# A change to a kernel

A Trainium2 kernel in raw Bass. Each change is traced through the code before it is run; then its result is given, and at the end why.

## The inputs

From the reference program:

~~~python
kernel_name = 'mk_decoder_postln_d2_seqx_r4_c6d460'
~~~

The reference program's inputs, by name, type and shape:

~~~text
x: float32 [4, 512, 512]
ctx_1024: float32 [4, 512, 256]
L0_attn_q_w: float32 [512, 512]
L0_attn_q_b: float32 [512]
L0_attn_k_w: float32 [512, 512]
L0_attn_k_b: float32 [512]
L0_attn_v_w: float32 [512, 512]
L0_attn_v_b: float32 [512]
L0_attn_o_w: float32 [512, 512]
L0_attn_o_b: float32 [512]
L0_xattn_in_proj_w: float32 [512, 256]
L0_xattn_conv_w: float32 [512, 1, 4]
L0_xattn_conv_b: float32 [512]
L0_xattn_x_proj_w: float32 [48, 512]
L0_xattn_dt_proj_w: float32 [512, 16]
L0_xattn_dt_proj_b: float32 [512]
L0_xattn_A_log: float32 [512, 16]
L0_xattn_D: float32 [512]
L0_ffn_w_fc: float32 [1280, 512]
L0_ffn_w_proj: float32 [512, 1280]
L1_attn_weight_qkv: float32 [768, 512]
L1_attn_weight_proj: float32 [512, 512]
L1_xattn_Wq: float32 [512, 2048]
L1_xattn_Wk: float32 [256, 2048]
L1_xattn_Wv: float32 [256, 2048]
L1_xattn_Wo: float32 [2048, 512]
L1_xattn_gq: float32 [128]
L1_xattn_gk: float32 [128]
L1_ffn_lut: float32 [16]
L1_ffn_gate_idx: int32 [1376, 512]
L1_ffn_up_idx: int32 [1376, 512]
L1_ffn_down_idx: int32 [512, 1376]
~~~

## The kernel

This version passes the check below. Parts that the changes do not touch are left out, as marked.

~~~python
from contextlib import ExitStack
import numpy as np
import concourse.bass as bass
from concourse import mybir
F32 = mybir.dt.float32
F32R = mybir.dt.float32r
I32 = mybir.dt.int32
U32 = mybir.dt.uint32
ALU = mybir.AluOpType
ACT = mybir.ActivationFunctionType
AX = mybir.AxisListType
P = 128
B, S, D = 4, 512, 512
KD = D // P
NT = S // P
# ... lines 16 to 18 left out
HD = D // H0
DI, NST, DTR, KW = 512, 16, 16, 4
KI = DI // P
F0 = 1280
KF0 = F0 // P
# ... lines 24 to 32 left out
NIDX = 3 * D * F1
# ... lines 34 to 43 left out
START = 1
STORED0 = 16
def after(c, per, k):
    return c * per + k
def tiles(n, size=P):
    return [(k, k * size, min(size, n - k * size)) for k in range((n + size - 1) // size)]
class Space:
    def __init__(self, nc, at):
        self.nc, self.at = nc, at
    def __call__(self, name, shape, dt=F32):
        t = self.nc.alloc_sbuf_tensor_at(name, shape, dt, offset=self.at)
        size = 4
        for n in shape[1:]:
# ... lines 57 to 59 left out
def build(nc, io, stages=5):
# ... lines 61 to 65 left out
    kept = [nc.dram_tensor(f"x{n}_dram", [B, S, D], F32).ap() for n in range(1, 6)]
    with ExitStack() as ctx:
        sems = []
        def sem(name):
            sems.append(ctx.enter_context(nc.semaphore(name)))
            return sems[-1]
        bank = [ctx.enter_context(nc.psum_tensor(f"bank{i}", [P, 512], F32)) for i in range(8)]
        sb = Space(nc, 16512)
        ident = sb("ident", [P, P])
        ones = sb("ones", [P, P])
        blockmask = sb("blockmask", [P, P])
        hmask = sb("hmask", [P, 4, H0])
        hexp = sb("hexp", [H0, D])
        xc = sb("xc", [P, 2, NT, D])
        xT_at = sb.at
        xT = sb("xT", [P, KD, S])
        xo = sb("xo", [P, NT, D])
        rsum = sb("rsum", [P, 2, D])
# ... lines 84 to 101 left out
        a_done = sem("a_done")
# ... lines 103 to 133 left out
        def evicted4(*name):
            return START + A0[3] + TILES4[name] + 1
# ... lines 136 to 199 left out
        PER_A = [0, 4 + KF0, 16, len(TILES4) // B, 4 + KF1]
        RING = [2, 4, 4, 3, 4]
        PER_V = [0, 4, 4, 4 * XH + 4, KF1 + 4]
        PER_T = [8, 4, 4, 4, 4]
        A0, V0, T0 = ([sum(per[:n]) * B for n in range(6)] for per in (PER_A, PER_V, PER_T))
        A0 = [a + (1 if n >= 3 else 0) for n, a in enumerate(A0)]
# ... lines 206 to 210 left out
        def ln_first(dve, T, k, free, psum, x, scalar=None):
# ... lines 212 to 214 left out
            else:
                dve.scalar_tensor_tensor(rsum[:, k, :], psum, scalar, x, ALU.mult, ALU.add)\
# ... lines 217 to 228 left out
        def ln_pool_shift(pool, T, k, S):
# ... lines 230 to 232 left out
            pool.tensor_scalar(rstd[:, k, 2:3], mv[:, k, 0:1], rstd[:, k, 0:1], -1.0, ALU.mult, ALU.mult).then_inc(ln_shift, 1)
# ... lines 234 to 236 left out
        def ln_last(dve, T, k, dst):
            dve.wait_ge(ln_rstd, START + T + 1)
            dve.tensor_scalar(dst, rsum[:, k, :], mv[:, k, 0:1], rstd[:, k, 0:1],
                              ALU.subtract, ALU.mult).then_inc(ln_out, 1)
        s1 = Space(nc, shared_end)
        wq = s1("wq", [P, KD, D]); wk = s1("wk", [P, KD, D])
        wv = s1("wv", [P, KD, D]); wo = s1("wo", [P, KD, D])
# ... lines 244 to 247 left out
        rows = s1("rows", [6, D], F32R); pick = s1("pick", [6, 3, P], F32R); parts = s1("parts", [6, 4])
# ... lines 249 to 258 left out
        kp = s1("kp", [P, NT, D])
# ... lines 260 to 271 left out
        parts_set = sem("parts_set"); rows_hi = sem("rows_hi"); rows_ready = sem("rows_ready"); D_ready = sem("D_ready")
        conv_step = sem("conv_step"); u_ready = sem("u_ready")
        xdbl_copied = sem("xdbl_copied"); xdbl_stored = sem("xdbl_stored")
        b_loaded = [sem("b_loaded0"), sem("b_loaded1")]; c_loaded = [sem("c_loaded0"), sem("c_loaded1")]
        sp_e = sem("sp_e"); sp_p = sem("sp_p"); sp_s = sem("sp_s"); sp_l = sem("sp_l")
        sp_a = sem("sp_a"); dt_ready = sem("dt_ready"); du_ready = sem("du_ready")
        neg_ready = sem("neg_ready"); e_ready = sem("e_ready"); qk_ready = sem("qk_ready")
        kv_masked = sem("kv_masked"); z_ready = sem("z_ready")
        dA_ready = sem("dA_ready"); dBu_ready = sem("dBu_ready")
        scanned = sem("scanned"); hC_ready = sem("hC_ready"); y_added = sem("y_added")
        silu_ready = sem("silu_ready"); y_gated = sem("y_gated")
        NU = (NST // 2) * KI
        NW = NST // 2
        def unit_of(U):
            return U // KI, U % KI
        s2 = Space(nc, shared_end)
        w1 = s2("w1", [P, KD, F0]); w2 = s2("w2", [P, KF0, D])
        q2 = s2("q2", [P, KF0, D], F32R)
        q1 = s2("q1", [P, KD, F0], F32R)
        am = s2("am", [P, 2, 4])
        wabs = Space(nc, s2.at)("wabs", [P, KD * F0])
        hr = s2("hr", [P, 2, S]); h2 = s2("h2", [P, 2, S])
        x2_at = s2.at
        x_hi = s2("x_hi", [P, KD, S], F32R); x_lo = s2("x_lo", [P, KD, S], F32R)
        tneg = Space(nc, s2.at)("tneg", [P, KD * F0])
# ... lines 297 to 303 stand in the diff
        x_first = sem("x_first"); x2_loaded = sem("x2_loaded")
        qkv = s3("qkv", [P, 2, B, QKV])
        prod = s3("prod", [P, 2, KVH, QPK, HD])
        pv = s3("pv", [P, 2, KVH, QPK, HD])
        sc = s3("sc", [P, B * H0, B])
        smax = s3("smax", [P, B * H0]); ssum = s3("ssum", [P, B * H0])
        at3 = s3("at3", [P, B, D])
        at3T = s3("at3T", [P, KD, S])
        sce = s3("sce", [P, B * H0, B])
        pr_ready = sem("pr_ready"); sc_ready = sem("sc_ready")
        sm_max = sem("sm_max"); sm_sub = sem("sm_sub"); sm_exp = sem("sm_exp"); sm_sum = sem("sm_sum"); sm_one = sem("sm_one")
        p3_ready = sem("p3_ready"); at_first = sem("at_first"); pv_ready = sem("pv_ready"); at_added = sem("at_added")
        PAIRS = B * (B + 1) // 2
        ADDS = PAIRS - B
        def pairs_to(b):
            return b * (b + 1) // 2
        def adds_to(b):
            return b * (b - 1) // 2
        s4 = Space(nc, shared_end)
        oT = s4("oT", [P, XH, S]); woh = s4("woh", [P, 2, D])
        oT_end = s4.at
        s5w = Space(nc, oT_end)
        v4 = s4("v4", [P, 2, NT, 4 * XD])
        kt4 = s4("kt4", [P, NT, 4 * XD])
# ... lines 328 to 332 left out
        w_hi3 = Space(nc, s4.at)("w_hi3", [P, 2, D], F32R); w_lo3 = Space(nc, s4.at + 2 * 4 * D)("w_lo3", [P, 2, D], F32R)
# ... lines 334 to 345 left out
        wqkv = s3w("wqkv", [P, KD, QKV]); wpr = s3w("wpr", [P, KD, D])
# ... lines 347 to 369 left out
        wdn_lo = Space(nc, s5w.at)("wdn_lo", [P, KF1, D], F32R); wdn = s5w("wdn", [P, KF1, D])
        wg_hi = s5w("wg_hi", [P, KD, F1], F32R); wu_hi = s5w("wu_hi", [P, KD, F1], F32R)
        wdn_hi = s5w("wdn_hi", [P, KF1, D], F32R)
# ... lines 373 to 381 left out
        if max(s1.at, s5w.at, s4.at, s3w.at) > SBUF_END or s3.at > x2_at or x2_at + 4 * 2 * NT * D > early_at or s5.at > oT_end:
# ... lines 383 to 395 left out
        def _(sp):
# ... lines 397 to 416 left out
            for dst, name in ((qb, "q_b"), (cb, "conv_b"), (dtb, "dt_b"), (Dc, "D")):
# ... lines 418 to 449 left out
            if stages >= 2:
                sp.wait_ge(bank_full, START + USES["kv", B - 1, 0] + 1)
                sp.dma_start(w1[:], io["w_fc"].rearrange("(k p) n -> p k n", p=P)).then_inc(fc_loaded, 16)
                sp.wait_ge(ln_sum, START + after(B, 8, -4))
                weights(1, w2, io["w_proj"])
# ... lines 455 to 461 left out
            if stages >= 3:
# ... lines 463 to 471 left out
            if stages >= 4:
# ... lines 473 to 500 left out
                def back_wxq(c, hh):
                    if hh >= 2:
                        sp.wait_ge(a_done, evicted4(c, "q", hh - 2))
                    else:
                        sp.wait_ge(a_done, evicted4(c - 1, "q", XH + hh - 2))
                    sp.wait_ge(wxq_stored[hh % 2], START + 16 * (XH // 2))
                    sp.dma_start(wxq_s[:, hh % 2, :, :, :].rearrange("p e k n -> p (e k n)").bitcast(F32), wq_dram[hh, :, :]).then_inc(wxq_back[hh % 2], 16)
                def back_wxkv(c, g):
                    if g:
                        sp.wait_ge(a_done, max(evicted4(c, "v", g - 1, 3), evicted4(c, "k", g - 1, 3)))
                    else:
                        sp.wait_ge(a_done, evicted4(c - 1, "k", GROUPS - 1, 3))
# ... lines 513 to 537 left out
                for c in range(B):
                    for p in (c % 2,):
# ... lines 540 to 581 left out
                        if c == B - 1 and stages >= 5:
# ... lines 583 to 596 left out
            if stages >= 5:
                for c in range(1, B):
                    load_chunk(4, c, c % 2, rows_of)
            sp.wait_ge(stored, STORED0 + 16 * B * stages)
        @block.tensor
        def _(pe):
            def group(dst, pairs, inc=None):
                for k, (l, r) in enumerate(pairs):
                    m = pe.matmul(dst, l, r, start=(k == 0), stop=(k == len(pairs) - 1))
                if inc is not None:
                    m.then_inc(inc, 1)
            def a_bank(n, c, k):
                pe.wait_ge(a_done, START + A0[n] + after(c, PER_A[n], max(0, k + 1 - RING[n])))
                return bank[k % RING[n]]
            def a_ready(n, c, k):
                pe.wait_ge(a_done, START + A0[n] + after(c, PER_A[n], k + 1))
# ... lines 613 to 626 left out
            def in_project(c, et):
# ... lines 628 to 630 left out
                group(d[:, :], [(w_in[:, k, et * P:(et + 1) * P], ctxT[:, k, :]) for k in range(KC)], bank_full)
# ... lines 632 to 641 left out
            def queries(c, n):
                d = use("q", c, n)
                group(d[:, :], [(wq[:, k, n * P:(n + 1) * P], xT[:, k, :]) for k in range(KD)], bank_full)
            def keys(c, t):
                d = use("k", c, t)
                group(d[:, :], [(xT[:, k, t * P:(t + 1) * P], wk[:, k, :]) for k in range(KD)] + [(pick[:, 0, :], rows[:, :])], bank_full)
            def values(c, t):
# ... lines 649 to 651 left out
                group(d[:, :], [(xT[:, k, t * P:(t + 1) * P], wv[:, k, :]) for k in range(KD)] + [(pick[:, 1, :], rows[:, :])], bank_full)
            def in_xdbl(c):
                pe.wait_ge(u_ready, START + after(c, KI, KI))
                d = use("xdbl", c)
                group(d[0:DTR + 2 * NST, :], [(w_xp[:, k, :], u[:, k, :]) for k in range(KI)], bank_full)
            def in_dt(c, et):
                pe.wait_ge(xdbl_copied, START + c + 1)
                d = use("dt", c, et)
                group(d[:, :], [(w_dt[:, et * P:(et + 1) * P], xdbl[0:DTR, :])], bank_full)
            def keys_values(c, n, gs):
# ... lines 662 to 665 left out
                for a, g in enumerate(gs):
                    dst = d[:, a * (P + 2):(a + 1) * (P + 2)]
                    group(dst, [(kp[:, t, g * P:(g + 1) * P], va[:, t, g, :]) for t in range(NT)], bank_full if g in (2, 3) else None)
            def normalisers(c):
# ... lines 670 to 673 left out
                for t in range(NT):
                    group(d[:, t * H0:(t + 1) * H0], [(qp[:, g, t * P:(t + 1) * P], ksb[:, g, :]) for g in range(4)],
# ... lines 676 to 682 left out
            def spread(c, g):
# ... lines 684 to 686 left out
                group(d[:, :], [(hexp[:, g * P:(g + 1) * P], zr[:, :])], bank_full)
            def attend(c, g):
                d = use("at", c, g)
                group(d[:, :], [(kvb[:, g, :], qp[:, g, :])], bank_full)
            def project_out(c, t):
# ... lines 692 to 695 left out
                group(d[:, :], [(er[:, k // 2, k % 2, t * P:(t + 1) * P], wo[:, k, :]) for k in range(KD)] + [(pick[:, 2, :], rows[:, :])], bank_full)
# ... lines 697 to 763 left out
                            turn_x(c + 1, 3)
                    if U in (19, 20) and more:
                        in_dt(c + 1, 2 * U - 38)
                        in_dt(c + 1, 2 * U - 37)
                    if U in (21, 22):
                        spread(c, 2 * U - 42)
                        spread(c, 2 * U - 41)
                    if U in (23, 24):
                        attend(c, 2 * U - 46)
                        attend(c, 2 * U - 45)
                    if U in range(25, 29):
                        project_out(c, U - 25)
                    if U in range(29, 32) and more:
                        values(c + 1, U - 29)
                    w, et = unit_of(U)
                    G = c * NU + U
                    pe.wait_ge(hC_ready, START + G + 1)
                    pe.matmul(bank[4 + et][:, :], ident[:, :], h[:, G % HR, 0, :], start=False, stop=False)
                    pe.matmul(bank[4 + et][:, :], ident[:, :], h[:, G % HR, 1, :], start=False, stop=(w == NW - 1))\
                        .then_inc(y_added, 1)
            for t in range(NT):
                turn_gated(B - 1, t)
            if stages >= 2:
                def turn1(c):
                    turn(1, c, 0, xc[:, c % 2], x_loaded[c % 2], x_count(1, c // 2))
# ... lines 789 to 794 stand in the diff
                    for t in range(NT):
                        pe.wait_ge(ln_sum, START + T0[1] + after(c, 4, t + 1 - 4))
                        for f in range(KF0):
                            if t == 0:
                                pe.wait_ge(h_ready, START + after(c, KF0, f + 1))
# ... lines 800 to 816 stand in the diff
                def x_of2(c, b):
                    return xc[:, c, b, :] if c < 2 else x2[:, c - 2, b, :]
                def bank3(*name):
                    return a_bank(2, 0, TILES3[name])
                def ready3(*name):
                    a_ready(2, 0, TILES3[name])
                def turn2(c):
                    if c == 0:
                        pe.wait_ge(x_first, START + 16)
                    elif c == 1:
                        pe.wait_ge(x_loaded[1], START + x_count(2, 0))
                    else:
                        pe.wait_ge(x2_loaded, START + 32)
                    for k in range(KD):
                        d = bank3("x", c, k)
                        for b in range(B if c else B - 1):
                            m = pe.transpose(d[:, b * P:(b + 1) * P], x_of2(c, b)[:, k * P:(k + 1) * P], ident[:, :])
                        m.then_inc(a_full, 1)
                def turn_last2():
                    pe.wait_ge(ln_out, START + T0[1] + 4 * (B - 1) + 1)
                    d = bank3("xb", 0)
                    for k in range(KD):
                        m = pe.transpose(d[:, k * P:(k + 1) * P], xo[:, 0, k * P:(k + 1) * P], ident[:, :])
                    m.then_inc(a_full, 1)
                def project2(c, b):
# ... lines 842 to 845 left out
                    for n in range(2):
                        d = bank3("qkv", c, b, n)
                        group(d[:, 0:QKV // 2], [(xT[:, k, b * P:(b + 1) * P], wqkv[:, k, n * QKV // 2:(n + 1) * QKV // 2])
# ... lines 849 to 856 left out
                def out2(c, b):
                    ready3("at", c, b)
                    pe.wait_ge(ln_sum, START + T0[2] + after(c, 4, b + 1 - 4))
                    group(bank[4 + b][:, :], [(at3T[:, k, b * P:(b + 1) * P], wpr[:, k, :]) for k in range(KD)], v_full)
# ... lines 861 to 878 left out
            if stages >= 4:
# ... lines 880 to 886 left out
                def bank4(*name):
                    k = TILES4[name]
                    pe.wait_ge(a_done, START + A0[3] + max(0, k - 2))
# ... lines 890 to 898 left out
                def ready4(*name):
                    pe.wait_ge(a_done, evicted4(*name))
# ... lines 901 to 952 left out
                def query_squares(c, hh):
                    ready4(c, "q", hh)
                    pe.wait_ge(rq_raw, START + after(c, XH, hh))
                    for t in range(NT):
                        m = pe.matmul(bank[3][:, t:t + 1], sq[:, t * P:(t + 1) * P], ones[:, 0:1], start=True, stop=True)
# ... lines 958 to 974 left out
                def weighted(c, hh):
                    ready4(c, "pT", hh, NT - 1)
                    d = bank4(c, "o", hh)
                    group(d[:, :], [(v4[:, hh // 4 % 2, k, (hh % 4) * P:(hh % 4 + 1) * P], pT[:, k, :]) for k in range(NT)], a_full)
# ... lines 979 to 1004 left out
                for c in range(B):
# ... lines 1006 to 1030 left out
                    if c == B - 1:
                        ready4(c, "o", XH - 1)
                        if stages >= 5:
# ... lines 1034 to 1049 left out
            if stages >= 5:
                def three(c, dst, w_hi, w_lo, f0, fw, inc):
                    for k in range(KD):
                        pe.wait_ge(a_done, START + A0[4] + after(c, PER_A[4], k + 1))
# ... lines 1054 to 1059 left out
                def gate_up(c, f, f0, fw):
# ... lines 1061 to 1063 left out
                    if f >= 2:
                        pe.wait_ge(a_done, START + A0[4] + after(c, PER_A[4], 4 + f - 1))
# ... lines 1066 to 1085 left out
                for c in range(B):
# ... lines 1087 to 1090 left out
                    if c + 1 < B:
                        pe.wait_ge(a_done, START + A0[4] + after(c, PER_A[4], PER_A[4]))
# ... lines 1093 to 1096 left out
        def _(act):
            def filled(n, c, k):
                act.wait_ge(a_full, START + A0[n] + after(c, PER_A[n], k + 1))
                return bank[k % RING[n]]
            def bring(dst, src, **more):
                act.activation(dst, src, ACT.Copy, **more).then_inc(a_done, 1)
# ... lines 1103 to 1155 left out
            def last_gated(c, t):
                ln_last_act(act, 8 * c + 4 + t, t % 2, xo[:, t, :])
# ... lines 1158 to 1178 left out
            for c in range(B):
                more = c + 1 < B
                for U in range(NU):
# ... lines 1182 to 1184 left out
                    for n in range(2):
# ... lines 1186 to 1210 left out
                        else:
# ... lines 1212 to 1215 left out
                            if U == 3 and c:
                                last_gated(c - 1, 0)
                                last_gated(c - 1, 1)
                            if U == 5 and c:
                                last_gated(c - 1, 2)
                                last_gated(c - 1, 3)
# ... lines 1222 to 1252 left out
                                    gate_x1(c)
            if stages >= 2:
                act.wait_ge(y_added, START + after(B, NU, 0))
                act.wait_ge(fc_loaded, START + 16)
                act.activation(wabs[:, :], w1[:, :, :].rearrange("p k n -> p (k n)"), ACT.Abs, accum_out=am[:, 0, 0:1])\
                    .then_inc(abs_sum, 1)
                act.wait_ge(abs_sum, START + 1)
                act.wait_ge(stage_loaded[1], START + 16)
                act.activation(wabs[:, :], w2[:, :, :].rearrange("p k n -> p (k n)"), ACT.Abs, accum_out=am[:, 0, 1:2])\
                    .then_inc(abs_sum, 1)
                def x_rounded(c):
                    for k in range(KD):
                        d = filled(1, c, k)
                        bring(x_hi[:, k, :], d[:, :])
                act.wait_ge(abs_sum, START + 2)
                x_rounded(0)
                for c in range(B):
                    for p in (c % 2,):
                        def rounded(f):
                            act.wait_ge(h2_ready, START + after(c, KF0, f + 1))
                            act.activation(h_hi[:, f, :], h2[:, f % 2, :], ACT.Copy).then_inc(h_rounded, 1)
                        for f in range(KF0):
                            d = filled(1, c, 4 + f)
                            act.wait_ge(h2_ready, START + after(c, KF0, max(0, f - 1)))
# ... lines 1277 to 1282 stand in the diff
            if stages >= 3:
                act.wait_ge(a_full, START + A0[2])
                def filled3(*name):
                    return filled(2, 0, TILES3[name])
                def x_turned(c):
                    w = S if c else (B - 1) * P
                    for k in range(KD):
                        d = filled3("x", c, k)
                        bring(xT[:, k, 0:w], d[:, 0:w])
                def last_turned():
                    d = filled3("xb", 0)
                    bring(xT[:, :, (B - 1) * P:S], d[:, :].rearrange("p (k s) -> p k s", k=KD))
                def projected(c, b):
                    if c >= 2 and b == 0:
                        act.wait_ge(at_first, START + after(c - 1, B, 0))
                        act.wait_ge(at_added, START + after(c - 1, ADDS, 0))
                    for n in range(2):
                        d = filled3("qkv", c, b, n)
                        bring(qkv[:, c % 2, b, n * QKV // 2:(n + 1) * QKV // 2], d[:, 0:QKV // 2])
                def exps(c, b):
                    s = sce[:, b * H0:(b + 1) * H0, 0:b + 1]
                    act.wait_ge(sm_sub, START + after(c, B, b + 1))
                    act.activation(s, s, ACT.Exp, scale=float(HD) ** -0.5).then_inc(sm_exp, 1)
                def turned(c, b):
                    d = filled3("at", c, b)
# ... lines 1308 to 1317 left out
                for c in range(B):
# ... lines 1319 to 1323 left out
                    if c == B - 1 and stages >= 4:
# ... lines 1325 to 1342 left out
            if stages >= 4:
                act.wait_ge(stage_loaded[3], START + L0[3])
                for c in range(B):
                    for p in (c % 2,):
# ... lines 1347 to 1367 left out
                        def queries(c, hh):
                            d = got(c, "q", hh)
                            act.activation(sq[:, :], d, ACT.Square)
                            bring(q_hi[:, :], d)
                        def turned_keys(c, hh):
# ... lines 1373 to 1375 left out
                            act.wait_ge(a_done, evicted4(c, "kT", hh))
# ... lines 1377 to 1398 left out
                        def round_out(hh):
# ... lines 1400 to 1402 left out
                            act.wait_ge(a_done, evicted4(c, "o", hh))
# ... lines 1404 to 1462 left out
            if stages >= 5:
                act.wait_ge(a_done, START + A0[4])
# ... lines 1465 to 1474 left out
                def y_turned(c):
                    for k in range(KD):
                        act.wait_ge(a_full, START + A0[4] + after(c, PER_A[4], k + 1))
# ... lines 1478 to 1486 left out
                dn = wd[2, :].rearrange("(f d) -> f d", d=D)
# ... lines 1488 to 1490 left out
                for c in range(B):
                    for f, f0, fw in tiles(F1):
                        act.wait_ge(a_full, START + A0[4] + after(c, PER_A[4], 4 + f + 1))
                        act.wait_ge(h5_ready, START + after(c, KF1, max(0, f - 1)))
                        act.activation(sg[0:fw, f % 2, :], bank[f % 2][0:fw, :], ACT.Silu).then_inc(a_done, 1)
# ... lines 1496 to 1511 left out
        def _(dve):
# ... lines 1513 to 1526 left out
            dve.memset(ones[:, :], 1.0).then_inc(ones_set, 1)
            dve.memset(va[:, :, :, P:P + 2], 1.0).then_inc(ones_column, 1)
            dve.wait_ge(A_exp, START + 1)
            dve.tensor_scalar(A[:, :, :], A[:, :, :], -1.0, None, ALU.mult).then_inc(A_neg, 1)
            dve.tensor_scalar(qbn[:, :], qb[:, :], -1.0, None, ALU.mult).then_inc(A_neg, 1)
# ... lines 1532 to 1534 left out
            def conv(c, et):
                d, free = full("in", c, et)
                dve.wait_ge(du_ready, START + after(c, KI, 0))
                dve.tensor_scalar(u[:, et, :], d[:, :], cw[:, et, KW - 1:KW], None, ALU.mult).then_inc(conv_step, 1)
                for j in range(KW - 2, -1, -1):
                    late = KW - 1 - j
                    dve.wait_ge(conv_step, START + after(c, 3 * KI, 3 * et + late))
                    dve.scalar_tensor_tensor(u[:, et, late:], d[:, 0:S - late], cw[:, et, j:j + 1], u[:, et, late:],
                                             ALU.mult, ALU.add).then_inc(conv_step if j else free, 1)
# ... lines 1544 to 1550 left out
            def minus_rest(c, m):
                two = slice(2 * m, 2 * m + 2)
                dve.wait_ge(sp_p, START + after(c, 2, m + 1))
                dve.scalar_tensor_tensor(e_t[:, two, :], one_e[:, two, :], -1.0, e_t[:, two, :], ALU.add, ALU.subtract).then_inc(sp_s, 1)
            def logs_rest(c):
                dve.wait_ge(sp_l, START + c + 1)
                for m in range(2):
                    two = slice(2 * m, 2 * m + 2)
                    dve.tensor_tensor(e_t[:, two, :], one_e[:, two, :], e_t[:, two, :], ALU.subtract).then_inc(sp_a, 1)
# ... lines 1560 to 1564 left out
            def unit(c, U):
# ... lines 1566 to 1569 left out
                for n in range(2):
                    dve.wait_ge(dA_ready, START + 2 * G + n + 1)
                    dve.tensor_tensor_scan(h[:, s, n, :], bank[2 + n][:, :], h[:, s, n, :], 0.0,
                                           ALU.mult, ALU.add).then_inc(scanned, 1)
# ... lines 1574 to 1579 left out
                dve.tensor_tensor(h[:, s, :, :], h[:, s, :, :], Cb[:, w % 2, :, :], ALU.mult).then_inc(hC_ready, 1)
            def key_value(c, g):
                d, free = full("kv", c, g // 3)
                a = g % 3 * (P + 2)
                dve.tensor_tensor(kvb[:, g, :], d[:, a:a + P], blockmask[:, :], ALU.mult).then_inc(kv_masked, 1)
                m = dve.tensor_tensor(ksb[:, g, :], hmask[:, g, :], d[:, a + P:a + P + 1].to_broadcast([P, H0]), ALU.mult)
                if g >= 2:
                    m.then_inc(free, 1)
            def normalise(c):
                d, free = full("z", c)
                zf = zT[:, :, :].rearrange("p t n -> p (t n)")
                dve.tensor_scalar(zf, d[:, 0:NT * H0], 1e-6, None, ALU.add).then_inc(free, 1)
                dve.wait_ge(*FREED["z", c])
                dve.reciprocal(zf, zf).then_inc(z_ready, 1)
            def attended(c, g):
                d, free = full("at", c, g)
                dve.wait_ge(*FREED["spread", c, g])
                dve.tensor_tensor(er[:, g // 2, g % 2, :], d[:, :], er[:, g // 2, g % 2, :], ALU.mult).then_inc(free, 1)
            def first(c, t):
                d, _ = full("out", c, t)
                ln_first(dve, after(c, 8, t), t % 2, after(c, 8, max(0, t - 1)), d[:, :], xc[:, c % 2, t, :])
            def gated(c):
                for et in range(KI):
                    dve.wait_ge(y_added, START + after(c, NU, NU - KI + et + 1))
                    dve.wait_ge(silu_ready, START + after(c, 2, et // 2 + 1))
                    dve.tensor_tensor(yacc[:, et, :], bank[4 + et][:, :], yacc[:, et, :], ALU.mult).then_inc(y_gated, 1)
            def first_gated(c, t):
                d, _ = full("yt", c, t)
# ... lines 1608 to 1613 stand in the diff
            dve.tensor_reduce(parts[:, 0:1], ident[0:6, 1:6:2], AX.X, ALU.add).then_inc(parts_set, 1)
            dve.tensor_reduce(parts[:, 1:4], ident[0:6, 0:6].rearrange("p (j e) -> p j e", e=2), AX.X, ALU.add).then_inc(parts_set, 1)
            dve.wait_ge(parts_set, START + 2)
            dve.tensor_scalar(parts[:, 0:1], parts[:, 0:1], -1.0, None, ALU.mult).then_inc(parts_set, 1)
            for j in range(3):
                dve.tensor_scalar(pick[:, j, :], ones[0:6, :], parts[:, 1 + j:2 + j], None, ALU.mult)
            for et in range(KI):
                dve.tensor_scalar(diagD[:, et, :], ident[:, :], Dc[:, et:et + 1], None, ALU.mult).then_inc(D_ready, 1)
            dve.wait_ge(parts_set, START + 3)
            dve.wait_ge(rows_hi, START + 1)
            dve.scalar_tensor_tensor(rows[:, :], rows[:, :], parts[:, 0:1], rows_in[0:6, :], ALU.mult, ALU.add).then_inc(rows_ready, 1)
            dve.wait_ge(consts_in, START + 32)
            for m in range(2):
                minus_rest(0, m)
            logs_rest(0)
            add_relu(0)
            for c in range(B):
                more = c + 1 < B
                for U in range(NU):
                    unit(c, U)
                    if U == 0 and c:
                        gated(c - 1)
                    if U == 1 and c:
                        first_gated(c - 1, 0)
                        first_gated(c - 1, 1)
                    if U == 3 and c:
                        first_gated(c - 1, 2)
                        first_gated(c - 1, 3)
# ... lines 1642 to 1644 left out
                        key(c, U - 4)
                    if U == 8:
                        key(c, 3)
                    if U in (5, 7, 9, 11) and more:
                        conv(c + 1, (U - 5) // 2)
                    if U in (10, 12, 14):
                        query(c, (U - 10) // 2)
                    if U == 15:
                        query(c, 3)
                    if U == 16:
                        key_value(c, 3)
                    if U == 18:
                        normalise(c)
                    if U in (23, 24):
                        attended(c, 2 * U - 46)
                        attended(c, 2 * U - 45)
                    if U == 24 and more:
                        minus_rest(c + 1, 0)
                        minus_rest(c + 1, 1)
                    if U == 27 and more:
                        logs_rest(c + 1)
                    if U == 28 and more:
                        add_relu(c + 1)
                    if U in range(26, 30):
# ... lines 1669 to 1709 stand in the diff
                        if c + 1 < B:
                            x_rest(c + 1)
                        dve.wait_ge(stored, STORED0 + 16 * B + 16 * c)
                        norms(1, c, lambda t: bank[4 + t][:, :], lambda t: xc[:, p, t, :], lambda t: xo[:, t, :], 0, 0,
                              scalar=am[:, 1, 1:2])
            if stages >= 3:
                dve.wait_ge(stage_loaded[2], START + L0[2])
                for c in range(B):
                    for p in (c % 2,):
                        def scores(c, b):
                            s = sc[:, b * H0:(b + 1) * H0, 0:b + 1]
                            dve.wait_ge(sm_sub, START + after(c, B, 0))
                            for a in range(b + 1):
                                n = pairs_to(b) + a
                                dve.wait_ge(pr_ready, START + after(c, PAIRS, n + 1))
                                dve.tensor_reduce(s[:, :, a], prod[:, n % 2, :, :, :].rearrange("p g r d -> p (g r) d"),
                                                  AX.X, ALU.add).then_inc(sc_ready, 1)
                            m = smax[:, b * H0:(b + 1) * H0]
                            dve.wait_ge(sc_ready, START + after(c, PAIRS, pairs_to(b + 1)))
                            dve.tensor_reduce(m, s, AX.X, ALU.max).then_inc(sm_max, 1)
                            dve.wait_ge(sm_max, START + after(c, B, b + 1))
                            dve.wait_ge(pv_ready, START + after(c, ADDS, 0))
                            dve.wait_ge(at_first, START + after(c, B, 0))
                            dve.tensor_tensor(sce[:, b * H0:(b + 1) * H0, 0:b + 1], s,
                                              m.rearrange("p (n a) -> p n a", a=1).to_broadcast([P, H0, b + 1]),
                                              ALU.subtract).then_inc(sm_sub, 1)
                        def attend(c, b):
# ... lines 1737 to 1742 left out
                            dve.tensor_tensor(s, s, r.rearrange("p (n a) -> p n a", a=1).to_broadcast([P, H0, b + 1]),
                                              ALU.mult).then_inc(p3_ready, 1)
                            if c:
                                dve.wait_ge(a_done, START + A0[2] + TILES3["at", c - 1, b] + 1)
                            dve.wait_ge(p3_ready, START + after(c, B, b + 1))
                            dst = at3[:, b, :].rearrange("p (g r d) -> p g r d", g=KVH, r=QPK)
                            dve.tensor_tensor(dst, weight(b, 0), part(c, 0, (QPK + 1) * HD, 1).to_broadcast([P, KVH, QPK, HD]), ALU.mult)\
# ... lines 1750 to 1788 left out
                        elif stages >= 4:
                            dve.wait_ge(ctx_rounded, START + 1)
                            dve.tensor_tensor(ctx_lo[:, :, :], ctx4[:, :, :], ctx_hi[:, :, :], ALU.subtract).then_inc(ctx_split, 1)
                            dve.wait_ge(wxk_rounded, START + 1)
                            dve.tensor_tensor(wxk_lo, wxk[:, :, :], wxk_hi, ALU.subtract).then_inc(wxk_split, 1)
                            dve.wait_ge(wxv_rounded, START + 1)
                            dve.tensor_tensor(wxv_lo, wxv[:, :, :], wxv_hi, ALU.subtract).then_inc(wxv_split, 1)
                        first(3)
                        last(3)
            if stages >= 4:
                dve.wait_ge(stage_loaded[3], START + L0[3])
                dve.tensor_tensor(g2[:, 2:3], g2[:, 0:1], g2[:, 1:2], ALU.mult).then_inc(g2_ready, 1)
# ... lines 1801 to 1849 left out
                def split_weights():
                    for k in range(KD):
                        dve.wait_ge(w_rounded, START + k + 1)
                        dve.tensor_tensor(wg_lo[:, k, :], wg[:, k, :], wg_hi[:, k, :], ALU.subtract).then_inc(gate_split, 1)
                    for k in range(KD):
                        dve.wait_ge(w_rounded, START + KD + k + 1)
                        dve.tensor_tensor(wu_lo[:, k, :], wu[:, k, :], wu_hi[:, k, :], ALU.subtract).then_inc(up_split, 1)
                def y_rest(c):
                    for k in range(KD):
                        dve.wait_ge(a_done, START + A0[4] + after(c, PER_A[4], k + 1))
                        dve.tensor_tensor(y_lo[:, k, :], bank[k][:, :], y_hi[:, k, :], ALU.subtract).then_inc(y_split, 1)
                for c in range(B):
                    for p in (c % 2,):
                        def key_norms(c, g, tiles):
                            for t in tiles:
                                dve.wait_ge(a_done, evicted4(c, "k", g, t))
                                dve.wait_ge(k_mean, START + after(c, 16, max(0, 4 * g + t - 3)))
                                dve.wait_ge(ln_out, START + T0[3])
                                for n in range(4):
# ... lines 1869 to 1871 left out
                                    dve.scalar_tensor_tensor(rsum[:, m // 4 % 2, n * XD:(n + 1) * XD], v, 1.0 / XD, v, ALU.mult, ALU.mult,
                                                             accum_out=kss[:, t, n:n + 1]).then_inc(k_sum, 1)
                        def key_scale(c, g):
                            for t in range(NT):
                                dve.wait_ge(k_pow, START + after(c, 16, 4 * g + t + 1))
                                v = kt4[:, t, 0:XD]
                                dve.tensor_scalar(v, v, kss[:, t, 0:1], None, ALU.mult).then_inc(k_scaled, 1)
                        def query_mean(c, hh):
                            dve.wait_ge(rq_full, START + after(c, XH, hh + 1))
                            dve.wait_ge(p_exp, START + after(c, 4 * XH, max(0, 4 * hh - 4)))
                            dve.tensor_scalar(rq[:, hh % 2, 0, :], bank[3][:, 0:4], 1.0 / XD, LN_EPS, ALU.mult, ALU.add).then_inc(rq_raw, 1)
                        def q_rest(c, hh):
                            dve.wait_ge(a_done, evicted4(c, "q", hh))
                            dve.tensor_tensor(q_lo[:, :], bank[TILES4[c, "q", hh] % 3][:, :], q_hi[:, :], ALU.subtract).then_inc(q_split, 1)
                        def k_rest(c, hh):
                            dve.wait_ge(k_rounded, START + after(c, XH, hh + 1))
                            dve.tensor_tensor(k_lo[:, :], kr[:, :], k_hi[:, :], ALU.subtract).then_inc(k_split, 1)
                        def wxq_rest(n):
                            dve.wait_ge(wxq_rounded, START + n + 1)
                            dve.tensor_tensor(wxq_lo[:, n % 2, :, :], wxq[:, n % 2, :, :], wxq_hi[:, n % 2, :, :], ALU.subtract).then_inc(wxq_split, 1)
                        def wxk_rest(n):
                            dve.wait_ge(wxk_rounded, START + n + 1)
                            dve.tensor_tensor(wxk_lo, wxk[:, :, :], wxk_hi, ALU.subtract).then_inc(wxk_split, 1)
                        def wxv_rest(n):
                            dve.wait_ge(wxv_rounded, START + n + 1)
                            dve.tensor_tensor(wxv_lo, wxv[:, :, :], wxv_hi, ALU.subtract).then_inc(wxv_split, 1)
                        def ctx_rest(n):
                            dve.wait_ge(ctx_rounded, START + n + 1)
                            dve.tensor_tensor(ctx_lo[:, :, :], ctx4[:, :, :], ctx_hi[:, :, :], ALU.subtract).then_inc(ctx_split, 1)
                        def x3_rest(c, ks):
                            for k in ks:
                                dve.wait_ge(a_done, evicted4(c, "x", k))
                                dve.tensor_tensor(x_lo3[:, k, :], bank[TILES4[c, "x", k] % 3][:, :], x_hi3[:, k, :], ALU.subtract).then_inc(x3_split, 1)
                        def out_rest(hh):
                            dve.wait_ge(o_rounded, START + after(c, XH, hh + 1))
                            dve.tensor_tensor(o_lo3[:, hh % 2, :], oT[:, hh, :], o_hi3[:, hh % 2, :], ALU.subtract)
                            dve.tensor_tensor(w_lo3[:, hh % 2, :], woh[:, hh % 2, :], w_hi3[:, hh % 2, :], ALU.subtract).then_inc(o_split, 1)
# ... lines 1909 to 1917 left out
                        for hh in range(XH):
                            for t in (0, 2):
# ... lines 1920 to 1926 left out
                                dve.scalar_tensor_tensor(sm4[:, 4 + t:6 + t], sm4[:, t:t + 2], -1.0, rq[:, hh % 2, 1, t:t + 2],
                                                         ALU.mult, ALU.mult).then_inc(nmax_ready, 2)
                            if hh % 4 == 3 and hh < XH - 1:
                                key_scale(c, hh // 4 + 1)
                            for t in (0, 2):
# ... lines 1932 to 1935 left out
                                for e in range(2):
                                    dve.tensor_scalar(p4[:, t + e, :], p4[:, t + e, :], sm4[:, 12 + t + e:13 + t + e], None, ALU.mult)\
# ... lines 1938 to 2029 left out
                        if c == B - 1 and stages >= 5:
# ... lines 2031 to 2044 left out
                        if c == B - 1:
                            for t in range(NT):
                                dve.wait_ge(ln_rstd, START + T + t + 1)
                                dve.tensor_scalar(xo[:, t, :], xo[:, t, :], mv[:, t, 0:1], rstd[:, t, 0:1],
                                                  ALU.subtract, ALU.mult).then_inc(ln_out, 1)
            if stages >= 5:
                for c in range(B):
                    for p in (c % 2,):
                        for f, f0, fw in tiles(F1):
                            dve.wait_ge(a_done, START + A0[4] + after(c, PER_A[4], 4 + f + 1))
                            dve.wait_ge(v_full, START + V0[4] + after(c, PER_V[4], f + 1))
                            dve.tensor_tensor(h5[0:fw, f % 2, :], bank[2 + f % 2][0:fw, :], sg[0:fw, f % 2, :], ALU.mult).then_inc(h5_ready, 1)
                            if c == 0:
                                dve.wait_ge(down_rounded, START + f + 1)
                                dve.tensor_tensor(wdn_lo[0:fw, f, :], wdn[0:fw, f, :], wdn_hi[0:fw, f, :], ALU.subtract)\
                                    .then_inc(down_split, 1)
                            dve.wait_ge(h5_rounded, START + after(c, KF1, f + 1))
                            dve.tensor_tensor(h5_lo[0:fw, f % HR5, :], h5[0:fw, f % 2, :], h5_hi[0:fw, f % HR5, :], ALU.subtract)\
# ... lines 2063 to 2068 left out
        def _(pool):
            def store_chunk(n, c):
                view = places_of if n == 2 else rows_of
                pool.wait_ge(ln_out, START + T0[n] + after(c, PER_T[n], PER_T[n]))
                pool.dma_start(view(kept[n] if n + 1 < stages else out, c), xo[:, :, :]).then_inc(stored, 16)
# ... lines 2074 to 2078 left out
            def inputs(c, et):
# ... lines 2080 to 2083 left out
                pool.tensor_tensor(du[:, et, :], dt[:, c % 2, et, :], u[:, et, :], ALU.mult).then_inc(du_ready, 1)
            def input_of(c, U):
# ... lines 2086 to 2093 left out
                pool.tensor_tensor(h[:, G % HR, :, :], du[:, et:et + 1, :].to_broadcast([P, 2, S]),
                                   Bb[:, w % 2, :, :], ALU.mult).then_inc(dBu_ready, 1)
# ... lines 2096 to 2116 left out
            def scores_of(c, b):
                for a in range(b + 1):
                    m = pairs_to(b) + a
                    if a == 0:
                        pool.wait_ge(a_done, START + A0[2] + TILES3["qkv", c, b, 1] + 1)
                    pool.wait_ge(sc_ready, START + after(c, PAIRS, max(0, m - 1)))
                    pool.tensor_tensor(prod[:, m % 2, :, :, :], part(c, b, 0, QPK),
                                       part(c, a, QPK * HD, 1).to_broadcast([P, KVH, QPK, HD]), ALU.mult).then_inc(pr_ready, 1)
            def values_of(c, b):
                for a in range(1, b + 1):
# ... lines 2127 to 2129 left out
                    pool.tensor_tensor(pv[:, m % 2, :, :, :], weight(b, a),
                                       part(c, a, (QPK + 1) * HD, 1).to_broadcast([P, KVH, QPK, HD]), ALU.mult).then_inc(pv_ready, 1)
# ... lines 2132 to 2159 left out
            def query_rms(c, hh):
# ... lines 2161 to 2165 left out
                pool.tensor_scalar(r[:, 1, :], r[:, 0, :], float(XD) ** -0.5, None, ALU.mult).then_inc(rq_pow, 1)
            def cross(c):
# ... lines 2168 to 2180 left out
                for t in range(NT):
# ... lines 2182 to 2187 left out
                    if c + 1 < B:
                        pool.wait_ge(ln_rstd, START + T + 1)
                        hold(pool)
                        pool.tensor_scalar(rstd[:, t, 2:3], mv[:, t, 0:1], rstd[:, t, 0:1], -1.0, ALU.mult, ALU.mult).then_inc(ln_shift, 1)
                if c == B - 1:
                    store_chunk(3, c)
            for n in range(1, min(stages, 5)):
# ... lines 2195 to 2208 left out
def kernel(**inp):
    import concourse.bacc as bacc
    from concourse.bass_utils import run_bass_kernel_spmd
    def arr(name, *shape):
        a = np.asarray(inp[name])
        return a.reshape(shape) if shape else a
# ... lines 2215 to 2217 left out
    plain = {"x": "x", "q_b": "L0_attn_q_b", "k_b": "L0_attn_k_b", "v_b": "L0_attn_v_b", "o_b": "L0_attn_o_b",
             "conv_b": "L0_xattn_conv_b", "dt_b": "L0_xattn_dt_proj_b", "D": "L0_xattn_D", "A_log": "L0_xattn_A_log",
# ... lines 2220 to 2222 left out
    for k in ("q_b", "conv_b", "dt_b", "D"):
# ... lines 2224 to 2233 left out
    host["c_hexp"] = (np.arange(H0)[:, None] == np.arange(D)[None, :] // HD).astype(np.float32)
    nc = bacc.Bacc("TRN2", target_bir_lowering=False, num_devices=1)
    host = {k: np.ascontiguousarray(v) for k, v in host.items()}
    io = {k: nc.dram_tensor(f"in_{k}", v.shape, mybir.dt.from_np(v.dtype), kind="ExternalInput").ap() for k, v in host.items()}
    io["out"] = nc.dram_tensor("out_x", [B, S, D], F32, kind="ExternalOutput").ap()
# ... lines 2239 to 2241 left out
~~~

## The check

Each version is built for the chip and then run in the instruction-level simulator with its race detector on. The run must end, and the outputs must be finite and agree with the reference within bounds. A version can fail by a data race, a semaphore race, a deadlock, NaN or inf, wrong values, a read of memory that it has not written, or a refusal by the build. The simulator fills memory that was never written with NaN and refuses most reads of bytes that still belong to an earlier tile.

## Change 1, to the kernel above

~~~diff
--- before.py
+++ after.py
@@ -297,7 +297,7 @@
         s2h = Space(nc, shared_end)
         h_hi = s2h("h_hi", [P, KF0, S], F32R); h_lo = s2h("h_lo", [P, KF0, S], F32R)
         fc_loaded = sem("fc_loaded"); abs_sum = sem("abs_sum"); abs_all = sem("abs_all"); thr_set = sem("thr_set")
-        tern = sem("tern")
+        tern = sem("tern"); below = sem("below")
         x_split = sem("x_split"); h2_ready = sem("h2_ready"); h_rounded = sem("h_rounded"); h_ready = sem("h_ready")
         s3 = Space(nc, shared_end)
         x2 = Space(nc, x2_at)("x2", [P, 2, NT, D])
@@ -789,6 +789,8 @@
                 def inner(c):
                     pe.wait_ge(x_split, START + after(c, KD, KD))
                     for f in range(KF0):
+                        if c == 0 and f == KF0 // 2:
+                            pe.wait_ge(tern, START + 2)
                         d = a_bank(1, c, 4 + f)
                         group(d[:, :], [(q1[:, k, f * P:(f + 1) * P], x[:, k, :]) for k in range(KD) for x in (x_hi, x_lo)], a_full)
                 def down1(c):
@@ -800,17 +802,20 @@
                             pe.matmul(bank[4 + t][:, :], h_hi[:, f, t * P:(t + 1) * P], q2[:, f, :], start=(f == 0), stop=False)
                             m = pe.matmul(bank[4 + t][:, :], h_lo[:, f, t * P:(t + 1) * P], q2[:, f, :], start=False, stop=(f == KF0 - 1))
                         m.then_inc(v_full, 1)
+                for n in range(2):
+                    pe.wait_ge(abs_sum, START + n + 1)
+                    if n:
+                        pe.wait_ge(thr_set, START + 1)
+                    group(bank[6][:, n:n + 1], [(ones[:, :], am[:, 0, n:n + 1])], abs_all)
                 pe.wait_ge(ln_sum, START + T0[1])
                 turn1(0)
-                pe.wait_ge(abs_sum, START + 2)
-                group(bank[6][:, 0:2], [(ones[:, :], am[:, 0, 0:2])], abs_all)
                 pe.wait_ge(tern, START + 1)
                 for c in range(B):
                     inner(c)
                     if c + 1 < B:
                         turn1(c + 1)
                     if c == 0:
-                        pe.wait_ge(tern, START + 2)
+                        pe.wait_ge(tern, START + 3)
                     down1(c)
             if stages >= 3:
                 pe.wait_ge(stage_loaded[2], START + L0[2])
@@ -1277,6 +1282,12 @@
                             act.activation(hr[:, f % 2, :], d[:, :], ACT.Relu, scale=am[:, 1, 0:1]).then_inc(a_done, 1)
                             if f:
                                 rounded(f - 1)
+                            if c == 0 and f == 0:
+                                act.wait_ge(tern, START + 2)
+                            if c == 0:
+                                act.wait_ge(a_done, START + A0[1] + 4 + f + 1)
+                                act.wait_ge(h_ready, START + max(0, f - 1))
+                                act.activation(h2[:, f % 2, :], hr[:, f % 2, :], ACT.Square).then_inc(h2_ready, 1)
                         rounded(KF0 - 1)
                         if c + 1 < B:
                             x_rounded(c + 1)
@@ -1608,6 +1619,21 @@
                 ln_first(dve, after(c, 8, 4 + t), t % 2, after(c, 8, 4 + max(0, t - 1)), d[:, :], x1[:, t, :])
             def last_gated(c, t):
                 ln_last(dve, after(c, 8, 4 + t), t % 2, xo[:, t, :])
+            def threshold(n):
+                dve.wait_ge(abs_all, START + n + 1)
+                dve.tensor_scalar(am[:, 1, n:n + 1], bank[6][:, n:n + 1], 1.0 / (D * F0), 1e-5, ALU.mult, ALU.max).then_inc(thr_set, 1)
+                dve.wait_ge(thr_set, START + 3 * n + 1)
+                dve.tensor_scalar(am[:, 1, 2 + n:3 + n], am[:, 1, n:n + 1], 0.7, None, ALU.mult).then_inc(thr_set, 1)
+                dve.wait_ge(thr_set, START + 3 * n + 2)
+                dve.tensor_scalar(am[:, 0, 2 + n:3 + n], am[:, 1, 2 + n:3 + n], -1.0, None, ALU.mult).then_inc(thr_set, 1)
+            def ternary(piece, n, w, q, a, b):
+                dve.wait_ge(abs_sum, START + 2)
+                dve.wait_ge(thr_set, START + 3 * n + 3)
+                dve.wait_ge(tern, START + piece)
+                t = tneg[:, 0:q.shape[1] * (b - a)].rearrange("p (k n) -> p k n", n=b - a)
+                dve.tensor_scalar(t, w[:, :, a:b], am[:, 0, 2 + n:3 + n], None, ALU.is_lt).then_inc(below, 1)
+                dve.wait_ge(below, START + piece + 1)
+                dve.scalar_tensor_tensor(q[:, :, a:b], w[:, :, a:b], am[:, 1, 2 + n:3 + n], t, ALU.is_gt, ALU.subtract).then_inc(tern, 1)
             for et in range(KI):
                 conv(0, et)
             dve.wait_ge(ident_loaded, START + 16)
@@ -1669,41 +1695,37 @@
                         first(c, U - 26)
             gated(B - 1)
             first_gated(B - 1, 0)
-            for t in range(1, NT):
-                first_gated(B - 1, t)
-                last_gated(B - 1, t - 1)
-            last_gated(B - 1, NT - 1)
+            first_gated(B - 1, 1)
+            last_gated(B - 1, 0)
+            if stages >= 2:
+                threshold(0)
+            first_gated(B - 1, 2)
+            last_gated(B - 1, 1)
+            first_gated(B - 1, 3)
+            if stages >= 2:
+                ternary(0, 0, w1, q1, 0, F0 // 2)
+                threshold(1)
+            last_gated(B - 1, 2)
+            last_gated(B - 1, 3)
             if stages >= 2:
                 def x_rest(c):
                     for k in range(KD):
                         dve.wait_ge(a_done, START + A0[1] + after(c, PER_A[1], k + 1))
                         dve.tensor_tensor(x_lo[:, k, :], bank[k][:, :], x_hi[:, k, :], ALU.subtract).then_inc(x_split, 1)
-                dve.wait_ge(abs_all, START + 1)
-                dve.tensor_scalar(am[:, 1, 0:2], bank[6][:, 0:2], 1.0 / (D * F0), 1e-5, ALU.mult, ALU.max).then_inc(thr_set, 1)
-                dve.wait_ge(thr_set, START + 1)
-                dve.tensor_scalar(am[:, 1, 2:4], am[:, 1, 0:2], 0.7, None, ALU.mult).then_inc(thr_set, 1)
-                dve.wait_ge(thr_set, START + 2)
-                dve.tensor_scalar(am[:, 0, 2:4], am[:, 1, 2:4], -1.0, None, ALU.mult).then_inc(thr_set, 1)
-                dve.wait_ge(thr_set, START + 3)
-                for n, w, q in ((0, w1, q1), (1, w2, q2)):
-                    wf = w[:, :, :].rearrange("p k n -> p (k n)")
-                    dve.wait_ge(abs_sum, START + 2)
-                    dve.wait_ge(tern, START + n)
-                    dve.tensor_scalar(tneg[:, :], wf, am[:, 0, 2 + n:3 + n], None, ALU.is_lt).then_inc(thr_set, 1)
-                    dve.wait_ge(thr_set, START + 3 + n + 1)
-                    if n == 0:
-                        x_rest(0)
-                    dve.scalar_tensor_tensor(q[:, :, :].rearrange("p k n -> p (k n)"), wf, am[:, 1, 2 + n:3 + n], tneg[:, :],
-                                             ALU.is_gt, ALU.subtract).then_inc(tern, 1)
+                x_rest(0)
+                ternary(1, 0, w1, q1, F0 // 2, F0)
+                ternary(2, 1, w2, q2, 0, D)
+                dve.wait_ge(tern, START + 3)
                 for c in range(B):
                     for p in (c % 2,):
                         def rest(f):
                             dve.wait_ge(h_rounded, START + after(c, KF0, f + 1))
                             dve.tensor_tensor(h_lo[:, f, :], h2[:, f % 2, :], h_hi[:, f, :], ALU.subtract).then_inc(h_ready, 1)
                         for f in range(KF0):
-                            dve.wait_ge(a_done, START + A0[1] + after(c, PER_A[1], 4 + f + 1))
-                            dve.wait_ge(h_ready, START + after(c, KF0, max(0, f - 1)))
-                            dve.tensor_tensor(h2[:, f % 2, :], hr[:, f % 2, :], hr[:, f % 2, :], ALU.mult).then_inc(h2_ready, 1)
+                            if c:
+                                dve.wait_ge(a_done, START + A0[1] + after(c, PER_A[1], 4 + f + 1))
+                                dve.wait_ge(h_ready, START + after(c, KF0, max(0, f - 1)))
+                                dve.tensor_tensor(h2[:, f % 2, :], hr[:, f % 2, :], hr[:, f % 2, :], ALU.mult).then_inc(h2_ready, 1)
                             if f:
                                 rest(f - 1)
                         rest(KF0 - 1)
~~~

### Trace

1. Hunks in order.
 - New semaphore `below`.
 - `inner`: at c=0, f=5 the tensor queue waits `tern` START+2.
 - The two threshold sums become two one-column matmuls into `bank[6]` (`abs_sum`, `thr_set`, `abs_all`), moved ahead of the `ln_sum` wait. `down1(0)` now waits `tern` START+3.
 - ScalarE: for c=0 it squares `hr` into `h2`, after waits on `tern`, `a_done` and `h_ready`.
 - VectorE: new `threshold(n)` (`am`, `bank[6]`, `thr_set`) and `ternary(piece, ...)` (`tneg`, `q1`, `q2`, `below`, `tern`).
 - The stage-1 tail is interleaved with these, the old block is removed, and the VectorE square is kept only for c≥1.

2. Counts on `thr_set`. `threshold(0)` raises it to START+3, waiting START+1 and START+2 between its ops. `threshold(1)` starts at START+3 and waits START+4 and START+5 (`3 * n + 1`, `3 * n + 2`). `ternary` waits START+3 for n=0 and START+6 for n=1. Above START, only VectorE increments it. Each scalar read from `am` therefore follows a completed write, as the Trainium skill's VectorE page requires for a same-engine read after write. The old `thr_set` waits inside the block went with it.

3. Counts on `tern` and `below`. Pieces 0, 1, 2 raise both to START+1, +2, +3. Does piece 1 overwrite `tneg` while piece 0 reads it? `dve.wait_ge(tern, START + piece)` closes that. `below` is waited as START+piece+1, between the write of `t` and its read.

4. Shapes. For w1 the slice is 4 × 640, so `t` is `tneg[:, 0:2560]` viewed (4, 640). The second piece takes columns 640 to 1280. For w2, 10 × 512 = 5120 = KD·F0, the whole of `tneg`. All operands are SBUF tensors starting at partition 0, so the two-input quadrant warning does not apply.

5. Does `bank[6]` get overwritten too early, now that the matmul precedes the `ln_sum` wait? Bank 6 held the y sum for et=2, read by `gated(B - 1)`. On the tensor queue `turn_gated(B - 1, t)` comes first; it transposes the gated result, and its wait lines are left out. A version that transposes `yacc` must follow `y_gated`, and `gated` increments that after reading the bank. Stage-1 passing tiles use a ring of two (`RING[0]` is 2), while banks 2 and 3 serve the scan and banks 4 to 7 the sums; the mapping itself is left out. Nothing printed puts "yt" in bank 6.

6. The second sum: does its write to bank 6 meet `threshold(0)` reading the bank? The tensor queue waits `thr_set` START+1, the completion of that read; the later ops of `threshold(0)` touch only SBUF. A `start` matmul clears bits, not data, and nothing accumulates in the bank. `down1(0)` rewrites bank 6 only after `tern` START+3, hence after `threshold(1)`.

7. Cycle at the tail? VectorE does firsts 0 and 1, last 0, then `threshold(0)`, which needs `abs_all` START+1. The tensor queue reaches that matmul after four `turn_gated` calls. Under a two-bank ring, tiles 2 and 3 need only firsts 0 and 1 to have freed banks, and those are done. ScalarE's first abs sum needs `y_added` and `fc_loaded`. After `thr_set` START+1 the second matmul needs `abs_sum` START+2, whose weight load waits `ln_sum` START+28, reached before the last gated tiles. `ternary(0)` then waits `abs_sum` START+2 and `threshold(1)` waits `abs_all` START+2; neither depends on lasts 2 or 3. `turn1(0)` waits for first 3, issued before `ternary(0)`. No cycle appears.

8. The first/last order is still 0, 1, last 0, 2, last 1, 3, last 2, last 3, so the two slots of `rsum` behave as before.

9. Does `ternary(0)` overwrite live stage-1 data through `q1` or `tneg`, being ahead of lasts 2 and 3? Those lasts read `rsum`, `mv`, `rstd` and write `xo`; `rsum` and `xo` lie below `shared_end`. The final `x1` reads belong to `first_gated(3)`, earlier on the same queue, and its PSUM wait follows the tensor transposes. `abs_sum` START+2 covers ScalarE's earlier work, and last 1 already waited on `ln_rstd`. `threshold(0)` writes only `am`, between ScalarE's accumulator word and `wabs`.

10. `wabs` against `tneg`: from `am`'s end, `hr` 4096 + `h2` 4096 + `x_hi` 8192 + `x_lo` 8192 = 24576 bytes. `wabs` is 20480, so `tneg` starts beyond it.

11. Aliases of w1 and w2. `h_hi` (20480 bytes) starts at `shared_end` and lies exactly on w1; `h_lo` lies on w2. Can `rounded(0)` overwrite w1 before piece 1 reads it? On ScalarE, f=0 runs `act.wait_ge(tern, START + 2)` before `rounded(0)` at f=1, so both w1 pieces are finished. `h_lo` is written by `rest(f)` after `dve.wait_ge(tern, START + 3)`, so w2 has been read.

12. Early tensor reads: f=0..4 read `q1` columns 0 to 639, while piece 1 writes 640 to 1279: disjoint. f=5 starts at 640 and waits START+2. `down1(0)` reads `q2` after START+3. `x_split` still gates `inner`, through `x_rest(0)` placed before piece 1.

13. The ScalarE square. f=0: `hr` slot 0, `tern` wait, `a_done` START+5 (four x copies plus this one), square. f=2: the `hr` write waits `h2_ready` START+1, so square 0 has read the slot; `rounded(1)`; then the square waits `h_ready` START+1, so `rest(0)` has read `h2` slot 0. VectorE's `rest(0)` needs only `h_rounded` START+1, given at f=1. f=9 waits `h_ready` START+8, from `rest(7)`, which needs `rounded(7)` at f=8. No cycle. `am[:, 1, 0:1]` as scale is ordered through `tern` START+1, the matmul and `a_full`.

14. Above START, `h2_ready` now has two incrementers. Can VectorE's c=1 increment meet a c=0 wait? ScalarE's `rounded(9)` and its c=1, f=0 wait both need START+10, given by ten squares. VectorE's first c=1 square waits `a_done` START+19, which follows that wait. The two sets are ordered.

15. Values: VectorE's product hr·hr becomes Square, which the skill's ScalarE page puts at a 1-ULP budget. Thresholds and weights use the same formulas per column.

16. Other readers of `tern` or `thr_set`, such as the stage-3 loading in the omitted sync lines, cannot be checked; a wait there for the old final `tern` value would now be short. No printed line shows one.

17. Forecast: the riskiest access is `h_hi` written over w1, closed by ScalarE's `tern` START+2 wait; bank 6 is closed by the `thr_set` wait. No fault is found in the printed lines, so the version should pass, with the omitted waits as the remaining risk.

Verdict before the run: it passes the check (chance of passing: 80 in 100).

### Result

The version passed the check.

## Why change 1 passed

A near version failed with a data race:

~~~text
RaceCondition: Single-core race (core 0)
WRITE(h_lo_109) without proper synchronization with prior op READ(w2_98) which is DVE instruction #708, but this WRITE is only synchronized with DVE instructions through #707.
[cut]
~~~

From that version to this one:

~~~diff
--- before.py
+++ after.py
@@ -1716,4 +1716,5 @@
                 ternary(1, 0, w1, q1, F0 // 2, F0)
                 ternary(2, 1, w2, q2, 0, D)
+                dve.wait_ge(tern, START + 3)
                 for c in range(B):
                     for p in (c % 2,):
~~~

It holds because the last read of `w2` is finished before its bytes are reused. `h_hi` and `h_lo` are 10 × 512 × 4 = 20480 bytes each, as are `w1` and `w2`, and both pairs start at `shared_end`, so `h_lo` lies on `w2`. The last instruction of `ternary(2, 1, w2, q2, 0, D)` reads `w2` and raises `tern` to START+3. `rest(0)` then writes `h_lo` on the same engine.

In the near version the first `rest` waits only for `h_rounded`. Through ScalarE's `act.wait_ge(tern, START + 2)`, that covers pieces 0 and 1. `dve.wait_ge(below, START + piece + 1)` covers piece 2's comparison, likely #707. Nothing covers the following read, #708. The message names `WRITE(h_lo_109)` against `READ(w2_98)` and says synchronisation ends at #707. The added `dve.wait_ge(tern, START + 3)` closes exactly that.

The deciding rule, that queue order alone does not order this write after an earlier read on VectorE, comes from the message. The Trainium skill's VectorE page measures the read-after-write case. `w1` under `h_hi` is kept by the START+2 wait on ScalarE. Whether the near version would go wrong on a chip is not run.

The trace in hindsight. The forecast was right. Step 11 decided it: it laid `h_lo` on `w2` and quoted the VectorE START+3 wait. Step 17 ranked `h_hi` over `w1` as riskiest; the near run shows that the `h_lo` side is also a single-wait risk.



Step 9 rested on "earlier on the same queue" for `x1`, whose address is left out; the near message shows that queue order alone does not close a write after a read. Steps 5 and 7 rested on left-out bank mapping and waits, and step 16 on unseen readers of `tern`. The pass settles these for the simulator only.

To carry over. When a change splits a weight pass into pieces and a later buffer aliases the weights, check that the first write to the alias waits for the last piece's final read, even on the same VectorE queue.
